# A change to a kernel

A Trainium2 kernel in raw Bass. Each change is traced through the code before it is run; then its result is given, and at the end why.

## The inputs

The reference program's inputs, by name, type and shape:

~~~text
x: float32 [32, 128, 2048]
cond_128: float32 [32, 128]
fside_S_0: float32 [128]
L0_cond_weight: float32 [128, 32, 9]
L0_cond_c_weight: float32 [128, 128]
L1_cond_W0: float32 [128, 128]
L1_cond_b0: float32 [128]
L1_cond_W1: float32 [128, 128]
L1_cond_b1: float32 [128]
L1_cond_W2: float32 [128, 8]
L1_cond_b2: float32 [8]
L1_cond_weight: float32 [8, 128, 128, 1]
L1_cond_bias_k: float32 [8, 128]
L2_cond_W0: float32 [128, 128]
L2_cond_b0: float32 [128]
L2_cond_W1: float32 [128, 128]
L2_cond_b1: float32 [128]
L2_cond_W2: float32 [128, 8]
L2_cond_b2: float32 [8]
L2_cond_weight: float32 [8, 128, 128, 1]
L2_cond_bias_k: float32 [8, 128]
L3_cond_weight: float32 [128, 32, 9]
L3_cond_c_weight: float32 [128, 128]
~~~

## The kernel

This version passes the check below.

~~~python
from contextlib import ExitStack
import concourse.bass as bass
from concourse import mybir
F32 = mybir.dt.float32
F32R = mybir.dt.float32r
ALU = mybir.AluOpType
ACT = mybir.ActivationFunctionType
AX = mybir.AxisListType
N, C, L = 32, 128, 2048
G = 4
GC = C // G
TAPS, PAD = 9, 4
PH = C // GC
S = L // PH
JB = 3
SLOTS = PH * JB + PH - 1
FIRST = PH - 1
K = 8
D = 128
DMA = 16
RELAY = G * DMA
ATT = 2 * K
BIAS = 2 * G + 1
def conditioned_residual_kernel(nc, x, cond, side, conv0_w, ctx0_w, mix1, mix2, conv3_w, ctx3_w, out):
    ctx = ExitStack()
    with ctx:
        def sb(name, shape, dt=F32):
            return ctx.enter_context(nc.sbuf_tensor(name, shape, dt))
        def sem(name):
            return ctx.enter_context(nc.semaphore(name))
        x_in = [sb(f"x_in{i}", [C, L]) for i in range(2)]
        x_phase = sb("x_phase", [C, PH, S])
        x_tap = sb("x_tap", [C, G, S])
        x_hi = [sb(f"x_hi{i}", [C, G, S + 2], F32R) for i in range(2)]
        x_lo = [sb(f"x_lo{i}", [C, G, S + 2], F32R) for i in range(2)]
        y_tap = sb("y_tap", [C, G, S])
        y_phase = sb("y_phase", [C, PH, S])
        y_hi = sb("y_hi", [C, PH, S], F32R)
        y_lo = sb("y_lo", [C, PH, S], F32R)
        z_phase = sb("z_phase", [C, PH, S])
        z_tap = sb("z_tap", [C, G, S])
        z_hi = [sb(f"z_hi{i}", [C, G, S + 2], F32R) for i in range(2)]
        z_lo = [sb(f"z_lo{i}", [C, G, S + 2], F32R) for i in range(2)]
        out_sb = [sb(f"out_sb{i}", [C, L]) for i in range(2)]
        taps0_hi = sb("taps0_hi", [C, JB, G, C], F32R)
        taps0_lo = sb("taps0_lo", [C, JB, G, C], F32R)
        taps3_hi = sb("taps3_hi", [C, JB, G, C], F32R)
        taps3_lo = sb("taps3_lo", [C, JB, G, C], F32R)
        mix1_w = sb("mix1_w", [C, K, C])
        mix2_wT = sb("mix2_wT", [C, K, C])
        mat1 = sb("mat1", [C, C])
        mat2T = sb("mat2T", [C, C])
        acc1 = sb("acc1", [C, C])
        acc2 = sb("acc2", [C, C])
        prod_hi = sb("prod_hi", [C, C], F32R)
        prod_lo = sb("prod_lo", [C, C], F32R)
        att_tab = sb("att_tab", [C, N, ATT])
        att_cur = [sb(f"att_cur{i}", [C, ATT]) for i in range(2)]
        agg = sb("agg", [C, 2, N])
        bias_tab = sb("bias_tab", [C, N + 2, BIAS])
        bias_cur = [sb(f"bias_cur{i}", [C, BIAS]) for i in range(2)]
        ident = sb("ident", [C, C])
        ones = sb("ones", [GC, C])
        o0, o1 = out_sb[0], out_sb[1]
        padded0 = o0[:, 0:GC * SLOTS].rearrange("o (c k) -> o c k", k=SLOTS)
        conv0_in = o0[:, 480:480 + GC * TAPS].rearrange("o (c k) -> o c k", k=TAPS)
        padded3 = o0[:, 768:768 + GC * SLOTS].rearrange("o (c k) -> o c k", k=SLOTS)
        conv3_in = o0[:, 1248:1248 + GC * TAPS].rearrange("o (c k) -> o c k", k=TAPS)
        side_rep = [o0[0:1, 1536:2048], z_phase[0:1, 3, :]]
        windows = [b[:, :, :].rearrange("c p s -> c (p s)")[:, 0:JB * PH * C]
                   .rearrange("o (j q m) -> o j q m", j=JB, q=PH) for b in (z_phase, z_tap)]
        z3 = z_tap[:, 3, :]
        ctx_in = [z3[:, 128 * l:128 * l + 128] for l in range(2)]
        condT = z3[:, 256:256 + N]
        cond_in = z3[0:N, 288:416]
        ctx_rep = [o1[:, 512 * l:512 * l + 512] for l in range(2)]
        side_in = sb("side_in", [1, C])[:, :]
        mlp_w = [[o1[:, 1024 + 256 * l + 128 * m:1152 + 256 * l + 128 * m] for m in range(2)] for l in range(2)]
        mlp_b = [[o1[:, 1536 + 2 * l + m:1537 + 2 * l + m] for m in range(2)] for l in range(2)]
        key_w = [o1[:, 1544 + K * l:1544 + K * l + K] for l in range(2)]
        key_b = [o1[0:1, 1560 + K * l:1560 + K * l + K] for l in range(2)]
        bias_k = [o1[0:K, 1576 + 128 * l:1704 + 128 * l] for l in range(2)]
        hid = [[o1[:, 1832 + 32 * (2 * l + m):1864 + 32 * (2 * l + m)] for m in range(2)] for l in range(2)]
        mixed_terms = o0[:, 0:N * K].rearrange("c (n k) -> c n k", k=K)
        mixed_sum = o0[:, 480:480 + N]
        soft = sb("soft", [N, 64])
        att_exp = [soft[:, K * l:K * l + K] for l in range(2)]
        att = [soft[:, 16 + K * l:16 + K * l + K] for l in range(2)]
        att_max = [soft[:, 32 + l:33 + l] for l in range(2)]
        att_sum = [soft[:, 34 + l:35 + l] for l in range(2)]
        att_inv = [soft[:, 36 + l:37 + l] for l in range(2)]
        attT_sb = sb("attT_sb", [K, 2, N])
        spread = sb("spread", [N, N, 2 * K])
        mix2_in = y_phase[:, :, :].rearrange("c p s -> c (p s)")[:, 0:K * C].rearrange("o (k i) -> o k i", i=C)
        ps = ctx.enter_context(nc.psum_tensor("ps", [C, 8, 512], F32))
        conv_w_in = [sem(f"conv_w_in{l}") for l in range(2)]
        ctx_w_in = [sem(f"ctx_w_in{l}") for l in range(2)]
        cond_arrived = sem("cond_arrived")
        side_arrived = sem("side_arrived")
        hidden_w_in = [sem(f"hidden_w_in{m}") for m in range(2)]
        hidden_b_in = sem("hidden_b_in")
        key_arrived = sem("key_arrived")
        bias_k_in = sem("bias_k_in")
        mix1_arrived = sem("mix1_arrived")
        mix2_arrived = sem("mix2_arrived")
        ident_step = sem("ident_step")
        padded_step = [sem(f"padded_step{l}") for l in range(2)]
        windows_cut = [sem(f"windows_cut{l}") for l in range(2)]
        windows_done = [sem(f"windows_done{l}") for l in range(2)]
        taps_hi_done = [sem(f"taps_hi_done{l}") for l in range(2)]
        taps_lo_done = [sem(f"taps_lo_done{l}") for l in range(2)]
        condT_psum = sem("condT_psum")
        condT_done = sem("condT_done")
        ctxT_psum = sem("ctxT_psum")
        ctx_rep_done = sem("ctx_rep_done")
        bias_psum = sem("bias_psum")
        bias_tab_done = sem("bias_tab_done")
        hidden_psum = sem("hidden_psum")
        hidden_done = sem("hidden_done")
        logits_psum = sem("logits_psum")
        max_done = sem("max_done")
        exp_done = sem("exp_done")
        att_step = sem("att_step")
        spread_done = sem("spread_done")
        attT_psum = sem("attT_psum")
        attT_done = sem("attT_done")
        att_tab_psum = sem("att_tab_psum")
        att_tab_done = sem("att_tab_done")
        agg_psum = sem("agg_psum")
        agg_done = sem("agg_done")
        mixed_psum = sem("mixed_psum")
        mixed_step = sem("mixed_step")
        mix2T_psum = sem("mix2T_psum")
        mix2T_done = sem("mix2T_done")
        halo_done = sem("halo_done")
        x0_halves = [sem(f"x0_half{h}") for h in range(2)]
        x_loaded = [sem(f"x_loaded{i}") for i in range(2)]
        x_phased = sem("x_phased")
        x_relaid = sem("x_relaid")
        x_split = sem("x_split")
        conv0_done = sem("conv0_done")
        y_evac = sem("y_evac")
        y_relaid = sem("y_relaid")
        y_split = sem("y_split")
        mats_step = sem("mats_step")
        cur_done = sem("cur_done")
        prod_done = sem("prod_done")
        prod_split = sem("prod_split")
        mix_done = sem("mix_done")
        z_evac = sem("z_evac")
        z_relaid = sem("z_relaid")
        z_split = sem("z_split")
        conv3_done = sem("conv3_done")
        bias_done = sem("bias_done")
        out_evac = sem("out_evac")
        out_stored = [sem(f"out_stored{i}") for i in range(2)]
        block = ctx.enter_context(nc.Block())
        def wait(eng, s, value):
            if not isinstance(value, int) or value > 0:
                eng.wait_ge(s, value)
        class Step:
            def __init__(self, half, parity):
                self.half, self.parity, self.i = half, parity, 2 * half + parity
            def has(self, d):
                return not isinstance(self.half, int) or 0 <= self.i + d < N
            def at(self, i):
                return isinstance(self.half, int) and self.i == i
            def par(self, d):
                return (self.parity + d) % 2
            def pair(self, d):
                return self.half + (self.parity + d) // 2
        LOOP = (2, (N - 4) // 2)
        def steps(eng, one):
            for i in range(2 * LOOP[0]):
                one(Step(i // 2, i % 2) if i else first)
            with eng.Fori(LOOP[0], LOOP[1]) as half:
                one(Step(half, 0))
                one(Step(half, 1))
            for i in range(2 * LOOP[1], N + 2):
                one(Step(i // 2, i % 2))
        first = Step(0, 0)
        def window_bank(l, j):
            return (j, (4, 5, 7)[j])[l]
        def x_splits(b):
            return 2 * (b + G)
        @block.sync
        def _(sp):
            def count(value):
                return value if isinstance(value, int) else sp.snap(sp.to_reg(value))
            def load_x(t, d):
                b, read = count(t.i + d), count(t.i + d - 1)
                src = x[b]
                wait(sp, x_phased, read)
                sp.dma_start(x_in[t.par(d)][:, :], src).then_inc(x_loaded[t.par(d)], DMA)
            def relay_x(t, d):
                b = t.i + d
                written, read = count(b + 1), 0 if t is first and d == 0 else count(x_splits(b - 1))
                wait(sp, x_split, read)
                wait(sp, x_phased, written)
                for g in range(G):
                    sp.dma_start(x_tap[:, g, :], x_phase[GC * g:GC * g + GC, :, :]).then_inc(x_relaid, DMA)
            def relay_y(t):
                read, written = count(2 * t.i), [count(G * t.i + g + 1) for g in range(G)]
                wait(sp, y_split, read)
                for g in range(G):
                    wait(sp, y_evac, written[g])
                    sp.dma_start(y_phase[GC * g:GC * g + GC, :, :], y_tap[:, g, :]).then_inc(y_relaid, DMA)
            def relay_z(t):
                written, read = count(2 * t.i), count(2 * (t.i - 1))
                wait(sp, z_evac, written)
                wait(sp, z_split, read)
                for g in range(G):
                    sp.dma_start(z_tap[:, g, :], z_phase[GC * g:GC * g + GC, :, :]).then_inc(z_relaid, DMA)
            def store(t):
                b, written = count(t.i - 3), count(G * PH * (t.i - 2))
                dst = out[b]
                wait(sp, out_evac, written)
                sp.dma_start(dst, out_sb[t.par(-3)][:, :]).then_inc(out_stored[t.par(-3)], DMA)
            def one(t):
                if t.has(1) and t is not first:
                    relay_x(t, 1)
                if t.has(3):
                    load_x(t, 3)
                if t.has(-3):
                    store(t)
                if t.has(0):
                    relay_y(t)
                if t.has(-1):
                    relay_z(t)
            sp.dma_start(conv0_in, conv0_w).then_inc(conv_w_in[0], DMA)
            for h in range(2):
                sp.dma_start(x_in[0][:, h * L // 2:(h + 1) * L // 2], x[0, :, h * L // 2:(h + 1) * L // 2])\
                  .then_inc(x0_halves[h], DMA)
            relay_x(first, 0)
            load_x(first, 1)
            sp.dma_start(mix2_in, mix2[6].rearrange("k o i -> o k i")).then_inc(mix2_arrived, DMA)
            sp.dma_start(mix1_w[:, :, :], mix1[6].rearrange("k o i -> o k i")).then_inc(mix1_arrived, DMA)
            load_x(first, 2)
            relay_x(first, 1)
            sp.wait_ge(mix2T_psum, 2)
            steps(sp, one)
            b = N - 1
            for g in range(G):
                sp.wait_ge(out_evac, G * PH * b + PH * (g + 1))
                sp.dma_start(out[b, GC * g:GC * g + GC, :], out_sb[b % 2][GC * g:GC * g + GC, :])\
                  .then_inc(out_stored[b % 2], DMA)
            sp.wait_ge(out_stored[0], DMA * (N // 2))
            sp.wait_ge(out_stored[1], DMA * (N // 2 - 1 + G))
        def pad_taps(eng, l, src, dst):
            eng.memset(dst, 0.0).then_inc(padded_step[l], 1)
            eng.wait_ge(conv_w_in[l], DMA)
            eng.wait_ge(padded_step[l], 1)
            eng.tensor_copy(dst[:, :, FIRST:FIRST + TAPS], src).then_inc(padded_step[l], 1)
            eng.wait_ge(ident_step, 2)
            eng.wait_ge(padded_step[l], 2)
            for g in range(G):
                r = slice(GC * g, GC * g + GC)
                eng.tensor_tensor(out=dst[r, :, FIRST + PAD], in0=dst[r, :, FIRST + PAD],
                                  in1=ident[r, GC * g:GC * g + GC], op=ALU.add).then_inc(padded_step[l], 1)
        def cut_windows(eng, l, src):
            eng.wait_ge(padded_step[l], 2 + G)
            for j in range(JB):
                for q in range(PH):
                    a = PH * (j - 1) - q + PAD + FIRST
                    eng.tensor_copy(windows[l][:, j, q, :].rearrange("o (c p) -> o c p", p=PH), src[:, :, a:a + PH])\
                       .then_inc(windows_cut[l], 1)
        @block.gpsimd
        def _(pool):
            pool.memset(ident[:, :], 0.0).then_inc(ident_step, 1)
            pool.wait_ge(ident_step, 1)
            pool.affine_select(out=ident[:, :], in_=ident[:, :], compare_op=ALU.not_equal, fill=1.0, base=0,
                               pattern=[[-1, C]], channel_multiplier=1).then_inc(ident_step, 1)
            pool.memset(ones[:, :], 1.0).then_inc(ident_step, 1)
            pool.memset(bias_tab[:, :, :], 0.0).then_inc(ident_step, 1)
            for l, m in enumerate((mix1, mix2)):
                pool.dma_start(mlp_b[l][0], m[1].rearrange("(c a) -> c a", a=1)).then_inc(hidden_b_in, DMA)
                pool.dma_start(mlp_b[l][1], m[3].rearrange("(c a) -> c a", a=1)).then_inc(hidden_b_in, DMA)
            for l, m in enumerate((mix1, mix2)):
                pool.dma_start(key_w[l], m[4]).then_inc(key_arrived, DMA)
                pool.dma_start(key_b[l], m[5].rearrange("(a k) -> a k", a=1)).then_inc(key_arrived, DMA)
            for buf in x_hi + x_lo + z_hi + z_lo:
                pool.memset(buf[:, :, 0:S + 2:S + 1].bitcast(F32), 0.0).then_inc(halo_done, 1)
            for l, m in enumerate((mix1, mix2)):
                pool.dma_start(bias_k[l], m[7]).then_inc(bias_k_in, DMA)
            pad_taps(pool, 1, conv3_in, padded3)
            cut_windows(pool, 1, padded3)
        HALOS = 8
        @block.scalar
        def _(act):
            def phase_x(t, d):
                b = t.i + d
                act.wait_ge(x_loaded[t.par(d)], DMA * (t.pair(d) + t.par(d)))
                wait(act, x_relaid, RELAY * b)
                act.activation(x_phase[:, :, :], x_in[t.par(d)][:, :].rearrange("c (s p) -> c p s", p=PH),
                               ACT.Copy).then_inc(x_phased, 1)
            def copy_bias(t):
                wait(act, y_evac, G * (t.i - 1))
                wait(act, z_evac, 2 * (t.i - 2))
                wait(act, out_evac, G * PH * (t.i - 3))
                act.activation(bias_cur[t.par(0)][:, :], bias_tab[:, t.i, :], ACT.Copy).then_inc(bias_done, 1)
            def evac_y(t, g):
                b = t.i
                if g == 0:
                    act.wait_ge(bias_done, b + 1)
                    wait(act, y_relaid, RELAY * b)
                act.wait_ge(conv0_done, G * b + g + 1)
                act.activation(y_tap[:, g, :], ps[:, g, :], ACT.Identity,
                               bias=bias_cur[t.par(0)][:, g:g + 1]).then_inc(y_evac, 1)
            def evac_z(t):
                b = t.i - 1
                act.wait_ge(bias_done, t.i + 1)
                wait(act, z_relaid, RELAY * b)
                for h in range(2):
                    act.wait_ge(mix_done, PH * b + 2 * h + 2)
                    bank = 4 if h == 0 else 0
                    act.activation(z_phase[:, 2 * h:2 * h + 2, :], ps[:, bank:bank + 2, :], ACT.Identity,
                                   bias=bias_cur[t.par(0)][:, 2 * G:BIAS]).then_inc(z_evac, 1)
            def evac_out(t):
                b = t.i - 2
                act.wait_ge(bias_done, t.i + 1)
                wait(act, out_stored[t.par(0)], DMA * t.pair(-2))
                o = out_sb[t.par(0)][:, :].rearrange("c (s p) -> c p s", p=PH)
                for g in range(G):
                    act.wait_ge(conv3_done, G * b + g + 1)
                    for q in range(PH):
                        act.activation(o[GC * g:GC * g + GC, q, :], ps[GC * q:GC * q + GC, 2 + g, :], ACT.Identity,
                                       bias=bias_cur[t.par(0)][GC * q:GC * q + GC, G + g:G + g + 1])\
                           .then_inc(out_evac, 1)
            def taps_high(l, j):
                hi, view = ((taps0_hi, "r g (o q) -> r g q o"), (taps3_hi, "r g (q o) -> r g q o"))[l]
                act.wait_ge(windows_done[l], j + 1)
                act.activation(hi[:, j, :, :].rearrange(view, q=PH),
                               ps[:, window_bank(l, j), :].rearrange("r (q g o) -> r g q o", q=PH, g=G), ACT.Copy)\
                   .then_inc(taps_hi_done[l], 1)
            def gelus(m):
                act.wait_ge(hidden_psum, m + 1)
                act.wait_ge(hidden_b_in, 4 * DMA)
                for l in range(2):
                    act.activation(hid[l][m], ps[:, 6, 64 + 32 * (2 * m + l):96 + 32 * (2 * m + l)], ACT.Gelu,
                                   bias=mlp_b[l][m]).then_inc(hidden_done, 1)
            def one(t):
                if t is not first:
                    if t.at(1):
                        act.wait_ge(bias_tab_done, 3)
                    copy_bias(t)
                    for g in range(G):
                        if t.has(0):
                            evac_y(t, g)
                        if g == 1 and t.has(2):
                            phase_x(t, 2)
                        if g < JB and t.at(1):
                            taps_high(1, g)
                if t.has(-1):
                    evac_z(t)
                if t.has(-2):
                    evac_out(t)
            act.dma_start(cond_in, cond).then_inc(cond_arrived, DMA)
            act.dma_start(mlp_w[0][0], mix1[0]).then_inc(hidden_w_in[0], DMA)
            act.dma_start(mlp_w[1][0], mix2[0]).then_inc(hidden_w_in[0], DMA)
            act.dma_start(mlp_w[0][1], mix1[2]).then_inc(hidden_w_in[1], DMA)
            act.dma_start(mlp_w[1][1], mix2[2]).then_inc(hidden_w_in[1], DMA)
            act.dma_start(ctx_in[0], ctx0_w).then_inc(ctx_w_in[0], DMA)
            act.dma_start(side_in, side.rearrange("(a c) -> a c", a=1)).then_inc(side_arrived, DMA)
            for j in range(JB):
                taps_high(0, j)
            act.dma_start(ctx_in[1], ctx3_w).then_inc(ctx_w_in[1], DMA)
            act.dma_start(conv3_in, conv3_w).then_inc(conv_w_in[1], DMA)
            gelus(0)
            gelus(1)
            phase_x(first, 1)
            act.wait_ge(max_done, 2)
            for l in range(2):
                act.activation(att_exp[l], ps[0:N, 6, 192 + K * l:192 + K * l + K], ACT.Exp,
                               bias=att_max[l], accum_out=att_sum[l]).then_inc(exp_done, 1)
            act.wait_ge(bias_tab_done, 1)
            copy_bias(first)
            evac_y(first, 0)
            evac_y(first, 1)
            evac_y(first, 2)
            for h in range(2):
                act.wait_ge(mix2T_psum, h + 1)
                act.activation(mix2_wT[:, 4 * h:4 * h + 4, :].rearrange("i k o -> i (k o)"), ps[:, 4 + h, :],
                               ACT.Copy).then_inc(mix2T_done, 1)
            evac_y(first, 3)
            phase_x(first, 2)
            steps(act, one)
        @block.vector
        def _(dve):
            def split(done, before, hi, lo, src):
                dve.tensor_copy(hi, src).then_inc(done, 1)
                dve.wait_ge(done, before + 1)
                dve.tensor_tensor(out=lo, in0=src, in1=hi.bitcast(F32), op=ALU.subtract).then_inc(done, 1)
            def split_x(t, d):
                b, p = t.i + d, t.par(d)
                dve.wait_ge(x_relaid, RELAY * (b + 1))
                wait(dve, conv0_done, G * (b - 1))
                split(x_split, x_splits(b - 1), x_hi[p][:, :, 1:S + 1], x_lo[p][:, :, 1:S + 1], x_tap[:, :, :])
            def split_y(t):
                b = t.i
                dve.wait_ge(y_relaid, RELAY * (b + 1))
                wait(dve, mix_done, PH * b)
                split(y_split, 2 * b, y_hi[:, :, :], y_lo[:, :, :], y_phase[:, :, :])
            def split_z(t):
                b, p = t.i - 2, t.par(-2)
                dve.wait_ge(z_relaid, RELAY * (b + 1))
                wait(dve, conv3_done, G * (b - 1))
                split(z_split, 2 * b, z_hi[p][:, :, 1:S + 1], z_lo[p][:, :, 1:S + 1], z_tap[:, :, :])
            def mix_matrices(t):
                b, cur = t.i, att_cur[t.par(0)]
                dve.tensor_copy(cur[:, :], att_tab[:, b, :]).then_inc(cur_done, 1)
                dve.wait_ge(cur_done, b + 1)
                wait(dve, prod_done, b)
                for k in range(K):
                    for l, (w, mat, acc) in enumerate(((mix1_w, mat1, acc1), (mix2_wT, mat2T, acc2))):
                        src, dst = (acc, mat) if k % 2 else (mat, acc)
                        if k:
                            dve.wait_ge(mats_step, 2 * K * b + 2 * (k - 1) + l + 1)
                        dve.scalar_tensor_tensor(out=dst[:, :], in0=w[:, k, :], scalar=cur[:, K * l + k:K * l + k + 1],
                                                 in1=(src if k else ident)[:, :], op0=ALU.mult, op1=ALU.add)\
                           .then_inc(mats_step, 1)
            def split_product(t, d):
                b = t.i + d
                dve.wait_ge(prod_done, b + 1)
                wait(dve, mix_done, PH * b)
                split(prod_split, 2 * b, prod_hi[:, :], prod_lo[:, :], ps[:, 6, 0:C])
            def one(t):
                if t.has(-2) and not t.at(N + 1):
                    split_z(t)
                if t.at(1):
                    split_product(t, -1)
                    taps_low(1)
                if t.has(1):
                    split_x(t, 1)
                if t.has(-1) and t.has(0) and not t.at(1):
                    split_product(t, -1)
                if t.has(0):
                    mix_matrices(t)
                    split_y(t)
                if t.at(N - 1):
                    split_product(t, 0)
            def taps_low(l):
                hi, lo, view = ((taps0_hi, taps0_lo, "r g (o q) -> r g q o"),
                                (taps3_hi, taps3_lo, "r g (q o) -> r g q o"))[l]
                for j in range(JB):
                    dve.wait_ge(taps_hi_done[l], j + 1)
                    dve.tensor_tensor(out=lo[:, j, :, :].rearrange(view, q=PH),
                                      in0=ps[:, window_bank(l, j), :].rearrange("r (q g o) -> r g q o", q=PH, g=G),
                                      in1=hi[:, j, :, :].rearrange(view, q=PH).bitcast(F32), op=ALU.subtract)\
                       .then_inc(taps_lo_done[l], 1)
            def bias_columns(l):
                view = "d (g o q) -> d g q o" if l == 0 else "d (g q o) -> d g q o"
                rep = ctx_rep[l].rearrange(view, g=G, q=PH)
                srep = side_rep[l].rearrange(view, g=G, q=PH)
                for q in range(PH):
                    dve.tensor_copy(rep[:, :, q, :], ps[:, 7, 128 * l:128 * l + 128].rearrange("d (g o) -> d g o", g=G))\
                       .then_inc(ctx_rep_done, 1)
                    dve.tensor_copy(srep[:, :, q, :], side_in.rearrange("d (g o) -> d g o", g=G))\
                       .then_inc(ctx_rep_done, 1)
            def bias_table(l):
                dve.tensor_copy(bias_tab[:, 2 * l:2 * l + N, G * l:G * l + G],
                                ps[:, 7, 256 + 128 * l:384 + 128 * l].rearrange("c (g n) -> c n g", g=G))\
                   .then_inc(bias_tab_done, 1)
            pad_taps(dve, 0, conv0_in, padded0)
            cut_windows(dve, 0, padded0)
            dve.wait_ge(condT_psum, 1)
            dve.tensor_copy(condT, ps[:, 6, 0:N]).then_inc(condT_done, 1)
            for h in range(2):
                dve.wait_ge(x0_halves[h], DMA)
                half = dve.tensor_copy(x_phase[:, :, h * S // 2:(h + 1) * S // 2],
                                       x_in[0][:, h * L // 2:(h + 1) * L // 2].rearrange("c (s p) -> c p s", p=PH))
            half.then_inc(x_phased, 1)
            taps_low(0)
            dve.wait_ge(logits_psum, 1)
            for l in range(2):
                dve.tensor_reduce(out=att_max[l], in_=ps[0:N, 6, 192 + K * l:192 + K * l + K], axis=AX.X, op=ALU.max,
                                  negate=True).then_inc(max_done, 1)
            dve.wait_ge(halo_done, HALOS)
            for g in range(G):
                dve.wait_ge(x_relaid, RELAY)
                split(x_split, 2 * g, x_hi[0][:, g, 1:S + 1], x_lo[0][:, g, 1:S + 1], x_tap[:, g, :])
                if g == 0:
                    dve.wait_ge(ctxT_psum, 2)
                    dve.wait_ge(side_arrived, DMA)
                    bias_columns(0)
                    bias_columns(1)
            for l in range(2):
                dve.wait_ge(exp_done, l + 1)
                dve.reciprocal(att_inv[l], att_sum[l]).then_inc(att_step, 1)
                dve.wait_ge(att_step, 2 * l + 1)
                dve.tensor_scalar(att[l], att_exp[l], att_inv[l], None, ALU.mult).then_inc(att_step, 1)
            dve.wait_ge(att_step, 4)
            dve.tensor_tensor(out=spread[:, :, :],
                              in0=soft[:, 16:32].rearrange("n (a k) -> n a k", a=1).to_broadcast([N, N, 2 * K]),
                              in1=ident[0:N, 0:N].rearrange("n (m a) -> n m a", a=1).to_broadcast([N, N, 2 * K]),
                              op=ALU.mult).then_inc(spread_done, 1)
            dve.wait_ge(bias_psum, 1)
            dve.wait_ge(ident_step, 4)
            bias_table(0)
            bias_table(1)
            dve.wait_ge(attT_psum, 1)
            dve.tensor_copy(attT_sb[:, :, :], ps[0:K, 6, 256:320].rearrange("k (l n) -> k l n", l=2))\
               .then_inc(attT_done, 1)
            dve.wait_ge(att_tab_psum, 1)
            dve.tensor_copy(att_tab[:, :, :], ps[:, 3, :].rearrange("c (n k) -> c n k", n=N)).then_inc(att_tab_done, 1)
            dve.wait_ge(agg_psum, 1)
            dve.tensor_copy(agg[:, :, :], ps[:, 6, 320:384].rearrange("c (l n) -> c l n", l=2)).then_inc(agg_done, 1)
            dve.wait_ge(mix1_arrived, DMA)
            dve.wait_ge(mix2T_done, 2)
            split_x(first, 1)
            dve.wait_ge(mixed_psum, 1)
            dve.wait_ge(att_tab_done, 1)
            dve.tensor_tensor(out=mixed_terms, in0=ps[:, 7, 0:N * K].rearrange("c (k n) -> c n k", k=K),
                              in1=att_tab[:, :, K:2 * K], op=ALU.mult).then_inc(mixed_step, 1)
            dve.wait_ge(mixed_step, 1)
            dve.tensor_reduce(out=mixed_sum, in_=mixed_terms, axis=AX.X, op=ALU.add).then_inc(mixed_step, 1)
            dve.wait_ge(agg_done, 1)
            for l in range(2):
                dve.wait_ge(mixed_step, 2 + l)
                dve.tensor_tensor(out=mixed_sum if l == 0 else bias_tab[:, 1:N + 1, 2 * G], in0=mixed_sum,
                                  in1=agg[:, l, :], op=ALU.add).then_inc(mixed_step if l == 0 else bias_tab_done, 1)
            mix_matrices(first)
            split_y(first)
            steps(dve, lambda t: None if t is first else one(t))
            b = N - 1
            for g in range(G):
                dve.wait_ge(z_relaid, RELAY * (b + 1))
                if g == 0:
                    dve.wait_ge(conv3_done, G * (b - 1))
                split(z_split, 2 * (b + g), z_hi[b % 2][:, g, 1:S + 1], z_lo[b % 2][:, g, 1:S + 1], z_tap[:, g, :])
        @block.tensor
        def _(pe):
            def conv_tile(g, bank, hi, lo, w_hi, w_lo, done):
                n = 0
                for j in range(JB):
                    for w, a in ((w_hi, hi), (w_hi, lo), (w_lo, hi)):
                        last = pe.matmul(ps[:, bank, :], w[:, j, g, :], a[:, g, j:j + S], start=(n == 0),
                                         stop=(n == 3 * JB - 1))
                        n += 1
                last.then_inc(done, 1)
            def conv0_tile(t, g):
                b = t.i
                if t is first:
                    pe.wait_ge(x_split, 2 * (g + 1))
                elif g == 0:
                    pe.wait_ge(x_split, x_splits(b))
                    wait(pe, z_evac, 2 * (b - 1))
                if g == 2:
                    wait(pe, out_evac, G * PH * (b - 3) + 2 * PH)
                if t.at(1) or t.at(2) and g >= 2:
                    pe.wait_ge(y_evac, G * (b - 1) + g + 1)
                conv_tile(g, g, x_hi[t.par(0)], x_lo[t.par(0)], taps0_hi, taps0_lo, conv0_done)
            def mix(t):
                b = t.i - 1
                pe.wait_ge(y_split, 2 * b + 2)
                pe.wait_ge(prod_split, 2 * b + 2)
                for q in range(PH):
                    bank = (4, 5, 0, 1)[q]
                    if q == 0:
                        wait(pe, out_evac, G * PH * (b - 1))
                    if q == 2 and t.has(0):
                        pe.wait_ge(y_evac, G * t.i + 2)
                    for n, (w, a) in enumerate(((prod_hi, y_hi), (prod_hi, y_lo), (prod_lo, y_hi))):
                        last = pe.matmul(ps[:, bank, :], w[:, :], a[:, q, :], start=(n == 0), stop=(n == 2))
                    last.then_inc(mix_done, 1)
            def product(t, d):
                b = t.i + d
                pe.wait_ge(mats_step, 2 * K * (b + 1))
                wait(pe, prod_split, 2 * b)
                pe.matmul(ps[:, 6, 0:C], mat1[:, :], mat2T[:, :], start=True, stop=True).then_inc(prod_done, 1)
            def conv3(t):
                b = t.i - 2
                if not t.at(N + 1):
                    pe.wait_ge(z_split, 2 * b + 2)
                for g in range(G):
                    if t.at(N + 1):
                        pe.wait_ge(z_split, 2 * (b + g + 1))
                    if g == 0 and t.has(0):
                        pe.wait_ge(y_evac, G * t.i + 4)
                    if g == 0 and not t.has(0):
                        wait(pe, out_evac, G * PH * b)
                    if g == 2 and t.has(-1):
                        pe.wait_ge(z_evac, 2 * (b + 1) + 1)
                    conv_tile(g, 2 + g, z_hi[t.par(0)], z_lo[t.par(0)], taps3_hi, taps3_lo, conv3_done)
            def one(t):
                for g in range(G):
                    if t.has(0) and t is not first:
                        conv0_tile(t, g)
                        if t.at(1) and g < JB:
                            tap_windows(1, g)
                    if g == 1 and t.has(-1) and t.has(0):
                        product(t, -1)
                if t.at(1):
                    pe.wait_ge(taps_lo_done[1], JB)
                if t.has(-1):
                    mix(t)
                if t.at(N - 1):
                    product(t, 0)
                if t.has(-2):
                    conv3(t)
            def tap_windows(l, j):
                pe.wait_ge(windows_cut[l], PH * (j + 1))
                if l == 1 and j == 0:
                    pe.wait_ge(mix2T_done, 2)
                if l == 1 and j == 2:
                    pe.wait_ge(bias_tab_done, 3)
                for q in range(PH):
                    last = pe.transpose(ps[:, window_bank(l, j), 128 * q:128 * q + 128], windows[l][:, j, q, :],
                                        ident[:, :])
                last.then_inc(windows_done[l], 1)
            def conv_biases():
                pe.wait_ge(ctx_rep_done, 4 * PH)
                for l in range(2):
                    for g in range(G):
                        o = ps[:, 7, 256 + 128 * l + N * g:256 + 128 * l + N * g + N]
                        pe.matmul(o, ctx_rep[l][:, 128 * g:128 * g + 128], condT, start=True, stop=False)
                        last = pe.matmul(o, side_rep[l][:, 128 * g:128 * g + 128], ones[0:1, 0:N], start=False,
                                         stop=True)
                last.then_inc(bias_psum, 1)
            def hidden(m):
                pe.wait_ge(hidden_w_in[m], 2 * DMA)
                if m == 0:
                    pe.wait_ge(condT_done, 1)
                else:
                    pe.wait_ge(hidden_done, 2)
                for l in range(2):
                    at = 64 + 32 * (2 * m + l)
                    last = pe.matmul(ps[:, 6, at:at + 32], mlp_w[l][m], condT if m == 0 else hid[l][0],
                                     start=True, stop=True)
                last.then_inc(hidden_psum, 1)
            def logits():
                pe.wait_ge(hidden_done, 4)
                pe.wait_ge(key_arrived, 4 * DMA)
                for l in range(2):
                    o = ps[0:N, 6, 192 + K * l:192 + K * l + K]
                    pe.matmul(o, hid[l][1], key_w[l], start=True, stop=False)
                    last = pe.matmul(o, ones[0:1, 0:N], key_b[l], start=False, stop=True)
                last.then_inc(logits_psum, 1)
            pe.wait_ge(ident_step, 3)
            pe.wait_ge(cond_arrived, DMA)
            pe.transpose(ps[:, 6, 0:N], cond_in, ident[0:N, 0:N]).then_inc(condT_psum, 1)
            for j in range(JB):
                tap_windows(0, j)
            hidden(0)
            hidden(1)
            logits()
            for l in range(2):
                pe.wait_ge(ctx_w_in[l], DMA)
                pe.transpose(ps[:, 7, 128 * l:128 * l + 128], ctx_in[l], ident[:, :]).then_inc(ctxT_psum, 1)
            pe.wait_ge(taps_lo_done[0], JB)
            conv0_tile(first, 0)
            conv_biases()
            pe.wait_ge(att_step, 4)
            for l in range(2):
                last = pe.transpose(ps[0:K, 6, 256 + N * l:256 + N * l + N], att[l], ident[0:N, 0:N])
            last.then_inc(attT_psum, 1)
            conv0_tile(first, 1)
            pe.wait_ge(spread_done, 1)
            pe.matmul(ps[:, 3, :], ones[0:N, :], spread[:, :, :].rearrange("n m k -> n (m k)"), start=True, stop=True)\
              .then_inc(att_tab_psum, 1)
            pe.wait_ge(mix2_arrived, DMA)
            for h in range(2):
                for k in range(4):
                    last = pe.transpose(ps[:, 4 + h, 128 * k:128 * k + 128], mix2_in[:, 4 * h + k, :], ident[:, :])
                last.then_inc(mix2T_psum, 1)
            conv0_tile(first, 2)
            pe.wait_ge(attT_done, 1)
            pe.wait_ge(bias_k_in, 2 * DMA)
            for l in range(2):
                last = pe.matmul(ps[:, 6, 320 + N * l:320 + N * l + N], bias_k[l], attT_sb[:, l, :], start=True, stop=True)
            last.then_inc(agg_psum, 1)
            pe.wait_ge(att_tab_done, 1)
            conv0_tile(first, 3)
            pe.wait_ge(agg_done, 1)
            pe.wait_ge(mix2T_done, 2)
            pe.wait_ge(bias_tab_done, 2)
            for k in range(K):
                last = pe.matmul(ps[:, 7, N * k:N * k + N], mix2_wT[:, k, :], agg[:, 0, :], start=True, stop=True)
            last.then_inc(mixed_psum, 1)
            steps(pe, one)
_INS = ['x', 'cond_128', 'fside_S_0', 'L0_cond_weight', 'L0_cond_c_weight',
        'L1_cond_W0', 'L1_cond_b0', 'L1_cond_W1', 'L1_cond_b1', 'L1_cond_W2', 'L1_cond_b2', 'L1_cond_weight',
        'L1_cond_bias_k', 'L2_cond_W0', 'L2_cond_b0', 'L2_cond_W1', 'L2_cond_b1', 'L2_cond_W2', 'L2_cond_b2',
        'L2_cond_weight', 'L2_cond_bias_k', 'L3_cond_weight', 'L3_cond_c_weight']
def kernel(**inputs):
    import numpy as _np
    import concourse.bacc as _bacc
    from concourse import mybir as _mybir
    from concourse.bass_utils import run_bass_kernel_spmd as _run
    nc = _bacc.Bacc("TRN2", target_bir_lowering=False, num_devices=1)
    arrays, a = {}, {}
    for name in _INS:
        v = _np.ascontiguousarray(inputs[name])
        if v.ndim == 4:
            v = v.reshape(v.shape[:3])
        arrays[f"in_{name}"] = v
        a[name] = nc.dram_tensor(f"in_{name}", v.shape, _mybir.dt.from_np(v.dtype), kind="ExternalInput").ap()
    out = nc.dram_tensor("out", (N, C, L), F32, kind="ExternalOutput").ap()
    mixes = [[a[f"L{l}_cond_{n}"] for n in ("W0", "b0", "W1", "b1", "W2", "b2", "weight", "bias_k")] for l in (1, 2)]
    conditioned_residual_kernel(nc, a['x'], a['cond_128'], a['fside_S_0'], a['L0_cond_weight'], a['L0_cond_c_weight'],
                                mixes[0], mixes[1], a['L3_cond_weight'], a['L3_cond_c_weight'], out)
    r = _run(nc, [arrays], core_ids=[0])
    return r.results[0]["out"]
~~~

## The check

Each version is built for the chip and then run in the instruction-level simulator with its race detector on. The run must end, and the outputs must be finite and agree with the reference within bounds. A version can fail by a data race, a semaphore race, a deadlock, NaN or inf, wrong values, a read of memory that it has not written, or a refusal by the build. The simulator fills memory that was never written with NaN and refuses most reads of bytes that still belong to an earlier tile.

## Change 1, to the kernel above

~~~diff
--- before.py
+++ after.py
@@ -134,6 +134,7 @@
         mix2T_done = sem("mix2T_done")
         halo_done = sem("halo_done")
         x0_halves = [sem(f"x0_half{h}") for h in range(2)]
+        x0_relaid = [sem(f"x0_relaid{g}") for g in range(G)]
         x_loaded = [sem(f"x_loaded{i}") for i in range(2)]
         x_phased = sem("x_phased")
         x_relaid = sem("x_relaid")
@@ -153,6 +154,7 @@
         conv3_done = sem("conv3_done")
         bias_done = sem("bias_done")
         out_evac = sem("out_evac")
+        out_evac_half = sem("out_evac_half")
         out_stored = [sem(f"out_stored{i}") for i in range(2)]
         block = ctx.enter_context(nc.Block())
         def wait(eng, s, value):
@@ -163,12 +165,15 @@
                 self.half, self.parity, self.i = half, parity, 2 * half + parity
             def has(self, d):
                 return not isinstance(self.half, int) or 0 <= self.i + d < N
+            def early(self, d):
+                return isinstance(self.half, int) and self.i + d < FILL
             def at(self, i):
                 return isinstance(self.half, int) and self.i == i
             def par(self, d):
                 return (self.parity + d) % 2
             def pair(self, d):
                 return self.half + (self.parity + d) // 2
+        FILL = 4
         LOOP = (2, (N - 4) // 2)
         def steps(eng, one):
             for i in range(2 * LOOP[0]):
@@ -181,6 +186,8 @@
         first = Step(0, 0)
         def window_bank(l, j):
             return (j, (4, 5, 7)[j])[l]
+        def mix_banks(t):
+            return (4, 5, 0, 1) if t.has(0) else (6, 7, 0, 1)
         def x_splits(b):
             return 2 * (b + G)
         @block.sync
@@ -198,7 +205,8 @@
                 wait(sp, x_split, read)
                 wait(sp, x_phased, written)
                 for g in range(G):
-                    sp.dma_start(x_tap[:, g, :], x_phase[GC * g:GC * g + GC, :, :]).then_inc(x_relaid, DMA)
+                    sp.dma_start(x_tap[:, g, :], x_phase[GC * g:GC * g + GC, :, :])\
+                      .then_inc(x0_relaid[g] if t is first and d == 0 else x_relaid, DMA)
             def relay_y(t):
                 read, written = count(2 * t.i), [count(G * t.i + g + 1) for g in range(G)]
                 wait(sp, y_split, read)
@@ -215,6 +223,8 @@
                 b, written = count(t.i - 3), count(G * PH * (t.i - 2))
                 dst = out[b]
                 wait(sp, out_evac, written)
+                if t.at(N + 1):
+                    sp.wait_ge(out_evac_half, PH // 2 * G)
                 sp.dma_start(dst, out_sb[t.par(-3)][:, :]).then_inc(out_stored[t.par(-3)], DMA)
             def one(t):
                 if t.has(1) and t is not first:
@@ -242,6 +252,7 @@
             b = N - 1
             for g in range(G):
                 sp.wait_ge(out_evac, G * PH * b + PH * (g + 1))
+                sp.wait_ge(out_evac_half, PH // 2 * (G + g + 1))
                 sp.dma_start(out[b, GC * g:GC * g + GC, :], out_sb[b % 2][GC * g:GC * g + GC, :])\
                   .then_inc(out_stored[b % 2], DMA)
             sp.wait_ge(out_stored[0], DMA * (N // 2))
@@ -290,9 +301,19 @@
             def phase_x(t, d):
                 b = t.i + d
                 act.wait_ge(x_loaded[t.par(d)], DMA * (t.pair(d) + t.par(d)))
-                wait(act, x_relaid, RELAY * b)
+                if t is first and d == 1:
+                    for g in range(G):
+                        act.wait_ge(x0_relaid[g], DMA)
+                else:
+                    act.wait_ge(x_relaid, RELAY * (b - 1))
                 act.activation(x_phase[:, :, :], x_in[t.par(d)][:, :].rearrange("c (s p) -> c p s", p=PH),
                                ACT.Copy).then_inc(x_phased, 1)
+            def high_x(t, d):
+                b, p = t.i + d, t.par(d)
+                act.wait_ge(x_relaid, RELAY * b)
+                wait(act, conv0_done, G * (b - 1))
+                act.wait_ge(x_split, x_splits(b - 1))
+                act.activation(x_hi[p][:, :, 1:S + 1], x_tap[:, :, :], ACT.Copy).then_inc(x_split, 1)
             def copy_bias(t):
                 wait(act, y_evac, G * (t.i - 1))
                 wait(act, z_evac, 2 * (t.i - 2))
@@ -312,7 +333,7 @@
                 wait(act, z_relaid, RELAY * b)
                 for h in range(2):
                     act.wait_ge(mix_done, PH * b + 2 * h + 2)
-                    bank = 4 if h == 0 else 0
+                    bank = mix_banks(t)[2 * h]
                     act.activation(z_phase[:, 2 * h:2 * h + 2, :], ps[:, bank:bank + 2, :], ACT.Identity,
                                    bias=bias_cur[t.par(0)][:, 2 * G:BIAS]).then_inc(z_evac, 1)
             def evac_out(t):
@@ -322,10 +343,11 @@
                 o = out_sb[t.par(0)][:, :].rearrange("c (s p) -> c p s", p=PH)
                 for g in range(G):
                     act.wait_ge(conv3_done, G * b + g + 1)
-                    for q in range(PH):
+                    mine = PH if t.has(0) else PH // 2
+                    for q in range(mine):
                         act.activation(o[GC * g:GC * g + GC, q, :], ps[GC * q:GC * q + GC, 2 + g, :], ACT.Identity,
                                        bias=bias_cur[t.par(0)][GC * q:GC * q + GC, G + g:G + g + 1])\
-                           .then_inc(out_evac, 1)
+                           .then_inc(out_evac, PH // mine)
             def taps_high(l, j):
                 hi, view = ((taps0_hi, "r g (o q) -> r g q o"), (taps3_hi, "r g (q o) -> r g q o"))[l]
                 act.wait_ge(windows_done[l], j + 1)
@@ -346,6 +368,8 @@
                     for g in range(G):
                         if t.has(0):
                             evac_y(t, g)
+                        if g == 1 and t.early(1):
+                            high_x(t, 1)
                         if g == 1 and t.has(2):
                             phase_x(t, 2)
                         if g < JB and t.at(1):
@@ -372,6 +396,7 @@
             for l in range(2):
                 act.activation(att_exp[l], ps[0:N, 6, 192 + K * l:192 + K * l + K], ACT.Exp,
                                bias=att_max[l], accum_out=att_sum[l]).then_inc(exp_done, 1)
+            high_x(first, 1)
             act.wait_ge(bias_tab_done, 1)
             copy_bias(first)
             evac_y(first, 0)
@@ -386,15 +411,17 @@
             steps(act, one)
         @block.vector
         def _(dve):
-            def split(done, before, hi, lo, src):
-                dve.tensor_copy(hi, src).then_inc(done, 1)
+            def split(done, before, hi, lo, src, high=True):
+                if high:
+                    dve.tensor_copy(hi, src).then_inc(done, 1)
                 dve.wait_ge(done, before + 1)
                 dve.tensor_tensor(out=lo, in0=src, in1=hi.bitcast(F32), op=ALU.subtract).then_inc(done, 1)
             def split_x(t, d):
                 b, p = t.i + d, t.par(d)
-                dve.wait_ge(x_relaid, RELAY * (b + 1))
+                dve.wait_ge(x_relaid, RELAY * b)
                 wait(dve, conv0_done, G * (b - 1))
-                split(x_split, x_splits(b - 1), x_hi[p][:, :, 1:S + 1], x_lo[p][:, :, 1:S + 1], x_tap[:, :, :])
+                split(x_split, x_splits(b - 1), x_hi[p][:, :, 1:S + 1], x_lo[p][:, :, 1:S + 1], x_tap[:, :, :],
+                      high=not t.early(d))
             def split_y(t):
                 b = t.i
                 dve.wait_ge(y_relaid, RELAY * (b + 1))
@@ -424,20 +451,25 @@
                 wait(dve, mix_done, PH * b)
                 split(prod_split, 2 * b, prod_hi[:, :], prod_lo[:, :], ps[:, 6, 0:C])
             def one(t):
+                if t.at(1) or t.at(2):
+                    split_product(t, -1)
+                if t.at(1):
+                    taps_low(1)
                 if t.has(-2) and not t.at(N + 1):
                     split_z(t)
-                if t.at(1):
-                    split_product(t, -1)
-                    taps_low(1)
                 if t.has(1):
                     split_x(t, 1)
-                if t.has(-1) and t.has(0) and not t.at(1):
+                if t.has(-1) and t.has(0) and not (t.at(1) or t.at(2)):
                     split_product(t, -1)
                 if t.has(0):
                     mix_matrices(t)
                     split_y(t)
                 if t.at(N - 1):
                     split_product(t, 0)
+                if t.at(N):
+                    split_last_z()
+                if not t.has(0):
+                    evac_half(t)
             def taps_low(l):
                 hi, lo, view = ((taps0_hi, taps0_lo, "r g (o q) -> r g q o"),
                                 (taps3_hi, taps3_lo, "r g (q o) -> r g q o"))[l]
@@ -476,13 +508,12 @@
                                   negate=True).then_inc(max_done, 1)
             dve.wait_ge(halo_done, HALOS)
             for g in range(G):
-                dve.wait_ge(x_relaid, RELAY)
+                dve.wait_ge(x0_relaid[g], DMA)
                 split(x_split, 2 * g, x_hi[0][:, g, 1:S + 1], x_lo[0][:, g, 1:S + 1], x_tap[:, g, :])
-                if g == 0:
-                    dve.wait_ge(ctxT_psum, 2)
-                    dve.wait_ge(side_arrived, DMA)
-                    bias_columns(0)
-                    bias_columns(1)
+            dve.wait_ge(ctxT_psum, 2)
+            dve.wait_ge(side_arrived, DMA)
+            bias_columns(0)
+            bias_columns(1)
             for l in range(2):
                 dve.wait_ge(exp_done, l + 1)
                 dve.reciprocal(att_inv[l], att_sum[l]).then_inc(att_step, 1)
@@ -493,6 +524,7 @@
                               in0=soft[:, 16:32].rearrange("n (a k) -> n a k", a=1).to_broadcast([N, N, 2 * K]),
                               in1=ident[0:N, 0:N].rearrange("n (m a) -> n m a", a=1).to_broadcast([N, N, 2 * K]),
                               op=ALU.mult).then_inc(spread_done, 1)
+            split_x(first, 1)
             dve.wait_ge(bias_psum, 1)
             dve.wait_ge(ident_step, 4)
             bias_table(0)
@@ -506,7 +538,6 @@
             dve.tensor_copy(agg[:, :, :], ps[:, 6, 320:384].rearrange("c (l n) -> c l n", l=2)).then_inc(agg_done, 1)
             dve.wait_ge(mix1_arrived, DMA)
             dve.wait_ge(mix2T_done, 2)
-            split_x(first, 1)
             dve.wait_ge(mixed_psum, 1)
             dve.wait_ge(att_tab_done, 1)
             dve.tensor_tensor(out=mixed_terms, in0=ps[:, 7, 0:N * K].rearrange("c (k n) -> c n k", k=K),
@@ -520,13 +551,24 @@
                                   in1=agg[:, l, :], op=ALU.add).then_inc(mixed_step if l == 0 else bias_tab_done, 1)
             mix_matrices(first)
             split_y(first)
+            def evac_half(t):
+                b = t.i - 2
+                dve.wait_ge(bias_done, t.i + 1)
+                dve.wait_ge(out_stored[t.par(0)], DMA * t.pair(-2))
+                o = out_sb[t.par(0)][:, :].rearrange("c (s p) -> c p s", p=PH)
+                for g in range(G):
+                    dve.wait_ge(conv3_done, G * b + g + 1)
+                    for q in range(PH // 2, PH):
+                        dve.tensor_scalar(o[GC * g:GC * g + GC, q, :], ps[GC * q:GC * q + GC, 2 + g, :],
+                                          bias_cur[t.par(0)][GC * q:GC * q + GC, G + g:G + g + 1], None, ALU.add)\
+                           .then_inc(out_evac_half, 1)
+            def split_last_z():
+                b = N - 1
+                dve.wait_ge(z_relaid, RELAY * (b + 1))
+                dve.wait_ge(conv3_done, G * (b - 1))
+                for g in range(G):
+                    split(z_split, 2 * (b + g), z_hi[b % 2][:, g, 1:S + 1], z_lo[b % 2][:, g, 1:S + 1], z_tap[:, g, :])
             steps(dve, lambda t: None if t is first else one(t))
-            b = N - 1
-            for g in range(G):
-                dve.wait_ge(z_relaid, RELAY * (b + 1))
-                if g == 0:
-                    dve.wait_ge(conv3_done, G * (b - 1))
-                split(z_split, 2 * (b + g), z_hi[b % 2][:, g, 1:S + 1], z_lo[b % 2][:, g, 1:S + 1], z_tap[:, g, :])
         @block.tensor
         def _(pe):
             def conv_tile(g, bank, hi, lo, w_hi, w_lo, done):
@@ -554,9 +596,11 @@
                 pe.wait_ge(y_split, 2 * b + 2)
                 pe.wait_ge(prod_split, 2 * b + 2)
                 for q in range(PH):
-                    bank = (4, 5, 0, 1)[q]
-                    if q == 0:
+                    bank = mix_banks(t)[q]
+                    if q == 0 and t.has(0):
                         wait(pe, out_evac, G * PH * (b - 1))
+                    if q == 2 and not t.has(0):
+                        pe.wait_ge(z_evac, 2 * b)
                     if q == 2 and t.has(0):
                         pe.wait_ge(y_evac, G * t.i + 2)
                     for n, (w, a) in enumerate(((prod_hi, y_hi), (prod_hi, y_lo), (prod_lo, y_hi))):
@@ -576,9 +620,11 @@
                         pe.wait_ge(z_split, 2 * (b + g + 1))
                     if g == 0 and t.has(0):
                         pe.wait_ge(y_evac, G * t.i + 4)
-                    if g == 0 and not t.has(0):
-                        wait(pe, out_evac, G * PH * b)
-                    if g == 2 and t.has(-1):
+                    if not t.has(0):
+                        pe.wait_ge(out_evac, G * PH * (b - 1) + PH * (g + 1))
+                        if t.at(N + 1):
+                            pe.wait_ge(out_evac_half, 2 * (g + 1))
+                    if g == 2 and t.has(0):
                         pe.wait_ge(z_evac, 2 * (b + 1) + 1)
                     conv_tile(g, 2 + g, z_hi[t.par(0)], z_lo[t.par(0)], taps3_hi, taps3_lo, conv3_done)
             def one(t):
~~~

### Trace

1. Inventory, in diff order.
 - New semaphores are `x0_relaid[0..3]` and `out_evac_half`. New helpers are `early`, `FILL = 4` and `mix_banks` (6,7,0,1 when `t.has(0)` is false).
 - SP: tile 0's relay increments `x0_relaid[g]`, and the last two stores also wait on `out_evac_half`.
 - ACT: `phase_x` waits move by one tile. `high_x` writes `x_hi` and increments `x_split`. `evac_z` takes its bank from `mix_banks`. `evac_out` keeps q 0,1 when `t.has(0)` is false and increments by 2.
 - DVE: `split` can skip its high part, `split_product` moves ahead at step 2, `split_x(first, 1)` moves earlier, `bias_columns` moves after four splits, and `evac_half` and `split_last_z` join `one`.
 - PE: waits change in `mix` and `conv3`.

2. Do the `x_relaid` counts still fit? Tile 0 no longer counts, so tiles 1..b give RELAY·b = 64b. `split_x` and `high_x` wait `RELAY * b`. `phase_x` for tile b needs tile b-1 out of `x_phase`: it waits `RELAY * (b - 1)`, which is 64 at b=2. For b=1 it waits all four `x0_relaid[g]` at 16. DVE's first splits each wait their own `x0_relaid[g]` and read only `x_tap[:, g, :]`. The counts agree.

3. Can two engines incrementing `x_split` confuse a wait? The four starting splits bring it to 8. `high_x(first, 1)` waits `x_splits(0)` = 8, then makes 9. DVE waits `before + 1` = 9, then makes 10. Tile 2 gives 11 by ACT and 12 by DVE; tile 3 gives 13 and 14. At step 3, tile 4 is not early (4 < 4 is false), so DVE makes 15 and 16. In the Fori `half` is not an int, so `early` is false. ACT's wait on `x_splits(b-1)` and DVE's on `before + 1` together order every hand-over, and no count can come from either of two increments.

4. Are `x_hi` and `x_tap` protected? `high_x` waits `conv0_done >= G*(b-1)`: 4 at b=2 and 8 at b=3, so the PE reader of the same parity has finished. The next relay waits `x_splits(b)`, reached only after DVE has seen ACT's high part. Column halos came from Pool; DVE waited `halo_done` before reaching 8, so ACT comes after them. ACT Copy into an F32R tile is already the form of `taps_high`.

5. Start-up cycle? DVE's `split_x(first, 1)` needs `high_x(first, 1)`, which follows the Exps. The Exps need `max_done`, made before the DVE splits. Tile 1's relay needs `x_split` 8 and `x_phased` 2; `phase_x(first, 1)` stands before the Exps and needs only tile 0's relay and its load. Earlier SP loads wait only `x_phased` 1. Meanwhile `bias_columns` needs `ctxT_psum` 2, which PE makes before `conv0_tile(first, 0)`. Nothing loops back.

6. Step 1. ACT's `high_x` for tile 2 waits x_relaid 128; SP issues that after `x_split` 10 and `x_phased` 3, made by `split_x(first, 1)` and `phase_x(first, 2)`. DVE is meanwhile in `split_product` and `taps_low(1)`, which needs ACT's `taps_high(1, 1)` after `high_x`. Since `high_x` needs nothing from DVE's step 1, this closes.

7. Step 2. DVE first waits `prod_done` 2 and `mix_done` 4. PE reaches the product after conv0 tiles 0 and 1, needing `x_split` 12, `z_evac` 2 and `mats_step` 32. All come from step 1 work. The later `split_z` waits z_relaid 64, issued by SP in step 1. ACT's `high_x` for tile 3 needs `x_split` 12 and `conv0_done` 8, again from step 1. At both steps progress is possible.

8. Middle trip: all `has` tests are true, so the bank order 4,5,0,1, four ACT evacuations of +1 and the old PE waits remain. The new `split_x` threshold 64b is the only shifted count on DVE.

9. Step 32, `mix` for tile 31 in banks 6,7,0,1. Bank 6 held the last product; `prod_split >= 64` means DVE has read it. Bank 7 was last read by `taps_low(1)`, and PE waited `taps_lo_done[1]` in step 1. The dropped `out_evac` wait guarded banks 4,5, no longer written here. Banks 0,1 held tile 30's mix; `z_evac >= 62` covers it. ACT reads `ps[:, 6:8]` after mix_done 126, then 0:2 after 128.

10. `conv3` at step 32 (b=30) waits out_evac 464 + 4(g+1): each bank of tile 29 is free. Dropping the `z_evac` wait at g=2 is sound because tile 30's mix in bank 4 was already waited for in step 31, and tile 31's mix lies elsewhere. At step 33 it waits 480 + 4(g+1) and half 2(g+1). ACT adds 2·2 per g and DVE 2 per g, so both readers of that bank are done.

11. Does DVE's order at the end lock? Step 32: `split_z` makes 62, then `split_last_z` waits z_relaid 2048. SP's `relay_z` needs `z_evac` 64 and `z_split` 62; its preceding store needs out_evac 480 from step 31. `evac_z` needs the mix, besides `bias_done` 33 and tile 30's relay (`z_relaid` 1984). `conv3_done` 120 is tile 29, the last reader of `z_hi[1]`. Only then `evac_half` waits conv3_done 121..124, which PE makes from z_split 62. No cycle appears.

12. Can ACT and DVE collide in the shared evacuation? Both may be in bank 2+g at once. ACT takes partitions 0-63 and DVE 64-127. The Trainium skill's PSUM page states that accesses in different quadrants of one bank run clean. In `out_sb` they write q 0,1 and q 2,3, interleaved words that are distinct. Their old readers: `evac_half` waits `out_stored` 240, the fifteen earlier stores of that parity. Scalars: step 32 uses `bias_cur[0]` and step 33 `bias_cur[1]`; no later copy overwrites what DVE reads, and `bias_done` 33/34 guards the first read.

13. Stores: tile 30 waits out_evac 496 and half 8. The final loop waits 496 + 4(g+1) and half 10..16, and DVE makes 16 in all. These match.

14. Operand rules: `tensor_scalar` has one PSUM tensor input and a [32,1] fp32 pointer scalar, with starts at multiples of 32; two SBUF tensor inputs never arise there. `then_inc(out_evac, 2)` is unusual: the Trainium skill's overview lists compute semaphores as incrementing by 1. The code shows no check on that value, and the arithmetic is right if 2 is accepted. This remains an open risk.

15. Forecast: no missing order or cycle was found. The riskiest access is DVE's half evacuation; `pe.wait_ge(out_evac_half, 2 * (g + 1))` and the quadrant split close it. The remaining doubt is the increment of 2, a possible refusal. A pass is expected.

Verdict before the run: it passes the check (chance of passing: 81 in 100).

### Result

The version passed the check.

## Why change 1 passed

A near version failed with a data race:

~~~text
PsumBankConflict: PSUM bank conflict (core 0): PE WRITE(ps) and the earlier Activation READ(ps) both use PSUM bank 0, partitions 0-31, and nothing orders them: the earlier instruction is Activation instruction #743 and engine PE is only synchronized with Activation instructions through #742.
Prior Instruction I-1006 : ACT Activation wait:S[mix_done]>=124 out=[dt.float32@z_phase_set+1024:[[2048, 128], [1, 1024]]] in=[dt.float32@ps_set:[[4096, 128], [1, 1024]], dt.float32@bias_cur1_set+8:[[9, 128], [1, 1]], 1, 0] func=ActivationFunctionType.Identity  update:S[z_evac]++1
[cut]
~~~

From that version to this one:

~~~diff
--- before.py
+++ after.py
@@ -600,4 +600,6 @@
                     if q == 0 and t.has(0):
                         wait(pe, out_evac, G * PH * (b - 1))
+                    if q == 2 and not t.has(0):
+                        pe.wait_ge(z_evac, 2 * b)
                     if q == 2 and t.has(0):
                         pe.wait_ge(y_evac, G * t.i + 2)
~~~

The place where the near version broke is the tail `mix` at step 32, where tile 31 goes to banks (6, 7, 0, 1). Banks 0 and 1 still held tile 30's mix, which ACT reads in `evac_z` at step 31.

The deciding rule is the Trainium skill's PSUM rule: two engines must not use one bank and quadrant unordered. The message reports a breach of it.

The near version lacked `pe.wait_ge(z_evac, 2 * b)`. Its message names the ACT read waiting `mix_done>=124`, which is 4·30 + 4: tile 30, second half. PE was ordered only through the instruction before it. That agrees with `conv3` at step 31, whose wait is `z_evac` 2·30 + 1 = 61, the first half only.

With b = 31 the restored line waits for 62, the increment of that very read.

In the earlier kernel `wait(pe, out_evac, G * PH * (b - 1))` stood at q == 0 without a condition. At b = 31 it waited for 480, and ACT issues and counts `evac_out` after `evac_z`, so tile 30's read was covered too. The change limits that wait to `t.has(0)`. In earlier steps `pe.wait_ge(y_evac, G * t.i + 2)` also covers banks 0 and 1.

The trace in hindsight. The forecast was right. Step 9 decided it: it moved to the tail banks and closed banks 0 and 1 with "`z_evac` >= 62 covers it", the line whose absence makes the near version race. Step 9 was incomplete: it named only banks 4 and 5 as guarded by the dropped `out_evac` wait, which had also covered banks 0 and 1 through ACT's order. Step 14's open doubt about `then_inc(out_evac, 2)` is settled for the build and simulator only; a chip was not run. Step 14 was the one place resting on unknown builder behaviour.

To carry over. When a change makes a wait conditional or moves a stage to other PSUM banks in the tail, list every bank which that wait covered, including those covered only through the other engine's order, and find the exact count that frees each one.
